# A change to a kernel

A Trainium2 kernel in raw Bass. Each change is traced through the code before it is run; then its result is given, and at the end why.

## The inputs

From the reference program:

~~~python
kernel_name = 'mk_decoder_preln_d1_seqx_r8_f1b4e3'
~~~

The reference program's inputs, by name, type and shape:

~~~text
x: float32 [32, 128, 128]
ctx_1024: float32 [32, 128, 128]
L0_attn_Wq: float32 [128, 128]
L0_attn_bq: float32 [128]
L0_attn_Wk: float32 [128, 128]
L0_attn_bk: float32 [128]
L0_attn_Wv: float32 [128, 128]
L0_attn_bv: float32 [128]
L0_attn_Wo: float32 [128, 128]
L0_attn_bo: float32 [128]
L0_xattn_Wq: float32 [128, 128]
L0_xattn_bq: float32 [128]
L0_xattn_Wk: float32 [128, 128]
L0_xattn_bk: float32 [128]
L0_xattn_Wv: float32 [128, 128]
L0_xattn_bv: float32 [128]
L0_ffn_centroids: float32 [8, 128]
L0_ffn_w1: float32 [8, 128, 512]
L0_ffn_b1: float32 [8, 512]
L0_ffn_w2: float32 [8, 512, 128]
L0_ffn_b2: float32 [8, 128]
L0_ffn_gamma: float32 [8, 128]
L0_ffn_beta: float32 [8, 128]
~~~

## The kernel

This version passes the check below. Parts that the changes do not touch are left out, as marked.

~~~python
import numpy as np
import concourse.bass as bass
from concourse import mybir
from contextlib import ExitStack
def preln_decoder_kernel(nc, T, out):
    F32 = mybir.dt.float32
    BF16 = mybir.dt.bfloat16
    I32 = mybir.dt.int32
    U32 = mybir.dt.uint32
    ALU = mybir.AluOpType
    ACT = mybir.ActivationFunctionType
    AX = mybir.AxisListType
    ds = bass.ds
    B, S, D = T["x"].shape
    E, _, F = T["w1"].shape
    H, HD = 16, 8
    G = 4
    NG = B // G
    GS = G * S
# ... lines 20 to 24 left out
    NTILE = B * S // 128 + E - 1
    NTC = NTILE + 1
# ... lines 27 to 29 left out
    SELF_SCALE = 1.0 / float(np.sqrt(D))
    HEAD_SCALE = 1.0 / float(np.sqrt(HD))
# ... lines 32 to 38 left out
    with ExitStack() as stack:
        def sb(name, shape, dt=F32):
            return stack.enter_context(nc.sbuf_tensor(name, shape, dt))
# ... lines 42 to 66 left out
        moments = [sb(f"moments_{i}", [128, G, 2]) for i in range(3)]
        var_eps = [sb(f"var_eps_{i}", [128, G]) for i in range(3)]
        rstd = [sb(f"rstd_{i}", [128, G]) for i in range(3)]
        centred = sb("centred", [128, GS])
# ... lines 71 to 98 left out
        x2 = sb("x2", [128, 2 * GS])
        feats = sb("feats", [128, GS])
        feats_t = sb("feats_t", [128, GS])
        var2 = sb("var2", [128, G])
        rstd2 = sb("rstd2", [128, G])
        pay = sb("pay", [128, G, PAY])
        aff = sb("aff", [128, B, E])
        aff_max = sb("aff_max", [128, G])
        aff_exp = sb("aff_exp", [128, G])
# ... lines 108 to 113 stand in the diff
        all_ones = sb("all_ones", [128, 128], BF16)
        tile_expert = sb("tile_expert", [128, NTC], I32)
        gather_idx = sb("gather_idx", [128, NTC], I32)
        scatter_idx = sb("scatter_idx", [128, NTC], I32)
        room = {"q": [q_stack[:, :].bitcast(F32), 0], "k": [k_stack[:, :].bitcast(F32), 0]}
        def carve(which, n, dt=F32):
            words = n if dt == F32 or dt == I32 else n // 2
            ap, at0 = room[which]
            room[which][1] = at0 + words
            assert at0 + words <= H * GS
            piece = ap[:, at0:at0 + words]
            return piece if dt == F32 else piece.bitcast(dt)
        ffn_row = [carve("q", PAY) for _ in range(RING)]
        ffn_row_t = [carve("k", D) for _ in range(2)]
        ffn_hid = [carve("q", F) for _ in range(2)]
        ffn_relu = [carve("q", F) for _ in range(2)]
        ffn_y = [carve("q", D) for _ in range(2)]
        ffn_out = [x_in[:, (E + n) * D:(E + n + 1) * D] for n in range(RING)]
        beta_cols = self_room[:, 0:E * 128]
# ... lines 133 to 138 stand in the diff
        s2_bank = ps("s2_bank", [128, 1024])
        pv_bank = ps("pv_bank", [128, 1024])
        self_bank = ps("self_bank", [128, 512])
        cross_bank = ps("cross_bank", [128, 512])
        hmax_bank = s1_bank[:, 512:576].bitcast(BF16)
        AFF = 896
        names = """x_loaded ctx_loaded qk_loaded vo_loaded cross_loaded ffn_loaded consts_made sel_made
            ln0_stats ln0_moments ln0_var ln0_rstd ln0_centred xn_ready
            ln1_stats ln1_moments ln1_var ln1_rstd ln1_centred xn2_ready
            ln2_stats ln2_moments ln2_var ln2_rstd ln2_centred feats_ready
            xn_transposed xn_t_ready q_done q_ready k_done k_ready v_done v_ready scores_done scores_ready
            topk_step neg_max_ready self_exp probs_ready inv_ready probs_n_ready probs_transposed probs_t_ready
            attn_done x_bo_ready x1_ready x1_bv_ready
            xn2_transposed xn2_t_ready xq_done xq_ready xq_rest_ready xq_part1 xq_split xq_stored xq_stacked
            ctx_transposed ctx_t_ready xk_done xk_ready xk_rest_ready xk_part1 xk_split xk_stored xk_stacked xv_done xv_ready ones_made
            s1_done s1_max hmax_step hmax_split hmax_transposed hmax_t_ready s2_done s2_exp pv_done
            wsum_inv_ready attended_ready x2_ready
# ... lines 156 to 162 stand in the diff
        s = {n: sem(n) for n in names}
        row_gathered = [sem(f"row_gathered_{r}") for r in range(RING)]
        row_scattered = [sem(f"row_scattered_{r}") for r in range(RING)]
        block = stack.enter_context(nc.Block())
        N_QK = 16 * 4
        N_VO = 16 * 4
        N_CROSS = 16 * 9
        N_FFN = 16 * (2 * E + 2)
        def wait_alone(eng, semaphore, n):
            eng.wait_ge(semaphore, n)
            if not isinstance(n, int):
                eng.nop(nofuse=True)
        def at(t, start, n, p=128):
            return t[0:p, ds(start, n)]
        def grouped(ap):
            return ap.rearrange("p (g n) -> p g n", g=G)
        def spread(ap, shape):
            return ap.to_broadcast(shape)
        def passes(eng, run):
            for g in range(-3, 2):
                run(g)
            with eng.Fori(2, NG - 4) as g:
                run(g)
            for g in range(NG - 4, NG + 1):
                run(g)
        def stages(g):
            if not isinstance(g, int):
                return True, True, True, True
# ... lines 191 to 196 stand in the diff
        eb = lambda ap: ap.rearrange("p (e b) -> p e b", b=B)
        chosen = carve("k", B * E)
        most = carve("k", B)
        counts = carve("k", 2 * E * B)
        running = carve("k", E * B)
        per_expert = carve("k", E)
        passed = carve("k", E * B)
        tiles_of = carve("k", E)
        tiles_end = carve("k", E)
        shift_of = carve("k", E)
        ones_f = carve("k", E * B)
        slot = carve("k", B)
# ... lines 209 to 215 stand in the diff
        expert_f = carve("k", NTC)
# ... lines 217 to 223 stand in the diff
                step[0] += 1
# ... lines 225 to 231 stand in the diff
            link(dve.tensor_tensor(be(chosen), aff[:, :, :], spread(most.rearrange("p (b a) -> p b a", a=1), [128, B, E]),
                                   ALU.is_equal))
            link(dve.tensor_scalar(per_expert, iota_f[:, 0:E], -1.0, float(E), ALU.mult, ALU.add))
            link(dve.tensor_tensor(be(chosen), be(chosen), spread(per_expert.rearrange("p (a e) -> p a e", a=1), [128, B, E]),
                                   ALU.mult))
            link(dve.tensor_reduce(most, be(chosen), AX.X, ALU.max))
            link(dve.tensor_tensor(onehot.rearrange("p (e b) -> p b e", b=B), be(chosen),
                                   spread(most.rearrange("p (b a) -> p b a", a=1), [128, B, E]), ALU.is_equal))
            dve.memset(ones_f, 1.0).then_inc(s["onehot_ready"], 1)
            dve.wait_ge(s["counts_done"], 1)
            link(dve.tensor_copy(counts, s1_bank[:, 0:2 * E * B]))
            total = counts[:, E * B:2 * E * B]
            dve.wait_ge(s["onehot_ready"], 1)
            link(dve.tensor_tensor_scan(running, ones_f, total, 0.0, ALU.mult, ALU.add))
            link(dve.tensor_reduce(per_expert, eb(total), AX.X, ALU.add))
            link(dve.tensor_scalar(chosen[:, 0:B], iota_f[:, 0:B], 128.0, None, ALU.mult))
            link(dve.tensor_tensor(eb(passed), spread(per_expert.rearrange("p (e a) -> p e a", a=1), [128, E, B]),
                                   spread(chosen[:, 0:B].rearrange("p (a b) -> p a b", a=1), [128, E, B]), ALU.is_gt))
            link(dve.tensor_reduce(tiles_of, eb(passed), AX.X, ALU.add))
            link(dve.tensor_tensor_scan(tiles_end, ones_f[:, 0:E], tiles_of, 0.0, ALU.mult, ALU.add))
            link(dve.tensor_tensor(shift_of, tiles_end, tiles_of, ALU.subtract))
            link(dve.scalar_tensor_tensor(shift_of, shift_of, 128.0, per_expert, ALU.mult, ALU.add))
            link(dve.tensor_tensor(shift_of, shift_of, eb(running)[:, :, B - 1], ALU.subtract))
            link(dve.tensor_tensor(running, running, total, ALU.subtract))
            link(dve.tensor_tensor(running, running, counts[:, 0:E * B], ALU.add))
            link(dve.tensor_tensor(eb(running), eb(running), spread(shift_of.rearrange("p (e a) -> p e a", a=1), [128, E, B]),
                                   ALU.add))
# ... lines 259 to 296 stand in the diff
                step(t // RING, t % RING)
            with eng.Fori(1, NTILE // RING) as i:
                for r in range(RING):
                    step(i, r)
            for t in range(NTILE // RING * RING, last):
                step(t // RING, t % RING)
        def tile(i, r, ahead):
            t = RING * i + r + ahead
            return t, (r + ahead) % RING, not isinstance(i, int) or 0 <= t < NTILE
        def expert_of(eng, t):
            col = tile_expert[0:1, t:t + 1] if isinstance(t, int) else tile_expert[0:1, ds(t, 1)]
# ... lines 308 to 320 stand in the diff
            pe.wait_ge(s["experts_ready"], 1)
            pe.wait_ge(s["b1_ready"], E)
            pe.wait_ge(s["w1_scaled"], E)
            def step(i, r):
                t, k, there = tile(i, r, 1)
                if there:
# ... lines 327 to 330 left out
                    pe.transpose(cross_bank[:, 0:128], ffn_row[k][:, 0:D], ident[:, :]).then_inc(s["row_transposed"], 1)
# ... lines 332 to 342 left out
                if there:
# ... lines 344 to 348 left out
                    for c in range(FC):
                        m = pe.matmul(bank[:, 0:D], ffn_relu[k % 2][:, c * 128:(c + 1) * 128],
                                      at(w2, e * (FC * D) + c * D, D), start=c == 0, stop=c == FC - 1)
                    m.then_inc(s["y_done"], 1)
            tiles(pe, step, -1, NTILE + 1)
        def ffn_vector(dve):
            def step(i, r):
                t, k, there = tile(i, r, 1)
                if there:
# ... lines 358 to 362 left out
                    dve.tensor_tensor(by_chunk(ffn_hid[k % 2]), by_chunk(s1_bank[:, (k % 2) * F:(k % 2 + 1) * F]),
                                      spread(at(b1_cols, e * FC, FC).rearrange("p (c a) -> p c a", a=1), [128, FC, 128]),
                                      ALU.add).then_inc(s["hid_ready"], 1)
                t, k, there = tile(i, r, 0)
                if there:
# ... lines 368 to 370 left out
                    dve.tensor_tensor(ffn_y[k % 2], bank[:, 0:D], at(b2_rows, e * D, D), ALU.add).then_inc(s["y_biased"], 1)
# ... lines 372 to 375 left out
                    dve.scalar_tensor_tensor(ffn_out[k], ffn_y[k % 2], ffn_row[k][:, 2 * D:2 * D + 1], ffn_row[k][:, D:2 * D],
                                             ALU.mult, ALU.add).then_inc(s["result_ready"], 1)
            tiles(dve, step, -1, NTILE)
        def ffn_scalar(act):
            def step(i, r):
                t, k, there = tile(i, r, 1)
                if there:
# ... lines 383 to 385 left out
                    act.activation(ffn_row_t[k % 2], cross_bank[:, 0:128], ACT.Copy).then_inc(s["row_t_ready"], 1)
                t, k, there = tile(i, r, 2)
                if there:
                    e = expert_of(act, t)
                    if not isinstance(i, int) or t >= 2:
                        act.wait_ge(s["hid_done"], t - 1)
                    act.activation(ffn_w1[k % 2], at(w1, e * F, F), ACT.Copy).then_inc(s["w1_picked"], 1)
                t, k, there = tile(i, r, 0)
                if there:
                    act.wait_ge(s["hid_ready"], t + 1)
# ... lines 396 to 410 stand in the diff
                    pool.indirect_dma_start(out=ffn_row[k], out_offset=None, in_=rows,
                                            in_offset=bass.IndirectOffsetOnAxis(ap=gather_idx[:, t:t + 1].bitcast(U32), axis=0))\
                        .then_inc(row_gathered[k], 16)
                if old >= 0:
                    pool.indirect_dma_start(out=out_rows,
                                            out_offset=bass.IndirectOffsetOnAxis(ap=scatter_idx[:, old:old + 1].bitcast(U32), axis=0),
# ... lines 417 to 422 left out
        def _(sp):
            def load_x(g):
                sp.dma_start(grouped(at(x_in, (g % 4) * GS, GS)),
# ... lines 426 to 440 left out
            def store(g, name, parts, scratch, reads):
                for a in range(NPART):
# ... lines 443 to 446 left out
                    sp.dma_start(scratch[:, a, :, :], parts[:, a, :]).then_inc(s[name + "_stored"], 16)
            def stack_parts(g, name, scratch, stacked, pieces):
# ... lines 449 to 453 left out
                for row, a, n in pieces:
                    src = scratch[:, a:a + n, :, :].rearrange("h c d t -> (c d) h t")
                    dst = stacked[row * HD:(row + n) * HD, ds(half(g) * H * GS, H * GS)]
                    sp.dma_start(dst.rearrange("p (h t) -> p h t", h=H), src).then_inc(s[name + "_stacked"], 16)
            def load_biases():
                wait_alone(sp, s["attn_done"], NG)
                wait_alone(sp, s["x_bo_ready"], NG)
                sp.dma_start(b1_cols[:, :], T["b1_t"]).then_inc(s["ffn_loaded"], 16)
                sp.dma_start(b2_rows, T["b2"].rearrange("e d -> (e d)").partition_broadcast(128)).then_inc(s["ffn_loaded"], 16)
            def run(g):
                has_f, has_c, has_e, has_s = stages(g)
                if isinstance(g, int) and g + 5 < NG:
# ... lines 466 to 469 left out
                if not isinstance(g, int) or 0 <= g + 1 < NG:
                    stack_parts(g + 1, "xk", k_scratch, k_stack, K_PIECES)
                    stack_parts(g + 1, "xq", q_scratch, q_stack, Q_PIECES)
                if not isinstance(g, int) or 0 < g + 3 < NG:
# ... lines 474 to 478 left out
                if isinstance(g, int) and g == NG - 3:
                    load_biases()
                if has_f:
                    wait_alone(sp, s["pay_ready"], g)
# ... lines 483 to 487 left out
            def load_ffn():
                for e in range(E):
                    sp.dma_start(at(w1, e * F, F), T["w1"][e, :, :]).then_inc(s["ffn_loaded"], 16)
                    sp.dma_start(at(w2, e * FC * D, FC * D).rearrange("p (c d) -> p c d", c=FC),
                                 T["w2"][e, :, :].rearrange("(c p) d -> p c d", c=FC)).then_inc(s["ffn_loaded"], 16)
            for g in range(-3, NG - 5):
# ... lines 494 to 496 left out
            with sp.Fori(NG - 5, NG - 3) as g:
                run(g)
            for g in range(NG - 3, NG):
                run(g)
            run(NG)
        def norm_stats(dve, n, src, base, g, ready, count):
# ... lines 503 to 505 left out
            for b in range(G):
                dve.bn_stats(stats[n][:, b, :], at(src, base + b * S, S)).then_inc(s[f"ln{n}_stats"], 1)
        def norm_moments(dve, n, g):
            for b in range(G):
                wait_alone(dve, s[f"ln{n}_stats"], G * g + b + 1)
                dve.bn_aggr(moments[n][:, b, :], stats[n][:, b, :]).then_inc(s[f"ln{n}_moments"], 1)
            dve.wait_ge(s[f"ln{n}_moments"], G * g + G)
            dve.tensor_scalar(var_eps[n][:, :], moments[n][:, :, 1], EPS, None, ALU.add).then_inc(s[f"ln{n}_var"], 1)
        def norm_rstd(pool, n, g):
            wait_alone(pool, s[f"ln{n}_var"], g + 1)
            pool.tensor_tensor(rstd[n][:, :], var_eps[n][:, :], minus_half[:, :], ALU.pow).then_inc(s[f"ln{n}_rstd"], 1)
        def norm_apply(pool, n, g, src, centred_buf, dst, done):
            shape = [128, G, S]
            pool.tensor_tensor(grouped(centred_buf), grouped(src), spread(moments[n][:, :, 0:1], shape),
                               ALU.subtract).then_inc(s[f"ln{n}_centred"], 1)
            wait_alone(pool, s[f"ln{n}_centred"], g + 1)
            wait_alone(pool, s[f"ln{n}_rstd"], g + 1)
            pool.tensor_tensor(grouped(dst), grouped(centred_buf),
                               spread(rstd[n][:, :].rearrange("p (g a) -> p g a", a=1), shape),
                               ALU.mult).then_inc(s[done], 1)
        @block.gpsimd
        def _(pool):
# ... lines 528 to 534 left out
            def later_constants():
                pool.memset(head_sel[:, :, :], 0.0).then_inc(s["consts_made"], 1)
                pool.memset(xv[:, :], 1.0).then_inc(s["ones_made"], 1)
                pool.memset(hmax_parts[:, :], 0.0).then_inc(s["ones_made"], 1)
                pool.memset(earlier[:, :], 1.0).then_inc(s["consts_made"], 1)
                pool.memset(all_ones[:, :], 1.0).then_inc(s["consts_made"], 1)
                pool.iota(iota_i[:, :], pattern=[[1, 128]], base=0, channel_multiplier=0).then_inc(s["consts_made"], 1)
                pool.iota(place_i[:, :], pattern=[[0, 1]], base=1, channel_multiplier=1).then_inc(s["consts_made"], 1)
                wait_alone(pool, s["consts_made"], 10)
# ... lines 544 to 549 stand in the diff
                    if i > 0:
                        wait_alone(pool, s["sel_made"], i)
                    pool.affine_select(out=head_sel[:, :, :], in_=head_sel[:, :, :], compare_op=ALU.not_equal, fill=1.0,
                                       base=-H * i, pattern=[[-1, H], [0, 128]], channel_multiplier=1)\
                        .then_inc(s["sel_made"], 1)
            def split_rest(g, name, full, rest, parts):
                wait_alone(pool, s[name + "_ready"], 2 * g + 2)
                if name == "xq":
                    wait_alone(pool, s["xk_split"], g + 1)
                elif later(g, 1):
                    wait_alone(pool, s["xq_split"], g)
                pool.tensor_tensor(rest[:, :], full[:, :], parts[:, 0, :], ALU.subtract).then_inc(s[name + "_rest_ready"], 1)
            def split_last(g, name, rest, parts):
                wait_alone(pool, s[name + "_part1"], g + 1)
                pool.tensor_tensor(parts[:, 2, :], rest[:, :], parts[:, 1, :], ALU.subtract).then_inc(s[name + "_split"], 1)
            def add_attended(g, j):
                n = G * g + j
                wait_alone(pool, s["attended_ready"], n + 1)
                pool.tensor_tensor(at(x2, half(g) * GS + j * S, S), at(x1_bv, (g % 4) * GS + j * S, S),
                                   attended[:, (j % 2) * S:(j % 2 + 1) * S], ALU.add).then_inc(s["x2_ready"], 1)
            def first_norm(h):
# ... lines 571 to 575 left out
                norm_apply(pool, 0, h, at(x_in, (h % 4) * GS, GS), centred[:, :], xn[:, :], "xn_ready")
            def scale_w1(e):
                wait_alone(pool, s["b1_done"], e + 1)
                pool.tensor_scalar(w1[:, e * F:(e + 1) * F], w1[:, e * F:(e + 1) * F], gamma_t[:, e:e + 1], 1.0,
                                   ALU.mult, ALU.mult).then_inc(s["w1_scaled"], 1)
            def run(g):
                has_f, has_c, has_e, has_s = stages(g)
                f, e, h = g - 1, g + 2, g + 3
                if isinstance(g, int) and g == NG - 1:
# ... lines 585 to 589 left out
                if has_f:
                    add_attended(f, 3)
                if not isinstance(g, int) or 0 <= e - 1 < NG:
                    split_last(e - 1, "xq", rest, xq_parts)
                if has_e:
                    if later(e, 1):
                        wait_alone(pool, s["x1_ready"], e)
                    pool.tensor_tensor(grouped(x_bo[:, :]), grouped(at(x_in, (e % 4) * GS, GS)),
                                       spread(bo_rows[:, :].rearrange("p (a n) -> p a n", a=1), [128, G, S]),
                                       ALU.add).then_inc(s["x_bo_ready"], 1)
                    split_rest(e, "xk", xk, rest, xk_parts)
                if has_c:
                    if later(g, 2):
                        wait_alone(pool, s["pay_ready"], g - 1)
                    add_attended(g, 0)
                if has_e:
                    split_last(e, "xk", rest, xk_parts)
                if has_f:
# ... lines 608 to 624 stand in the diff
                    wait_alone(pool, s["rstd2_step"], 3 * f + 2)
                    pool.tensor_scalar(var2[:, :], rstd2[:, :], 1.0, EPS, ALU.mult, ALU.add).then_inc(s["rstd2_step"], 1)
                    wait_alone(pool, s["rstd2_step"], 3 * f + 3)
# ... lines 628 to 634 stand in the diff
                    add_attended(g, 2)
                if isinstance(g, int) and g == NG - 1:
                    for expert in range(E // 2, E):
                        scale_w1(expert)
                if has_e:
                    pool.tensor_tensor(grouped(at(x1_bv, (e % 4) * GS, GS)), grouped(x1[:, :]),
                                       spread(xbv_rows[:, :].rearrange("p (a n) -> p a n", a=1), [128, G, S]),
                                       ALU.add).then_inc(s["x1_bv_ready"], 1)
                if has_f:
                    wait_alone(pool, s["rstd2_ready"], f + 1)
                    pool.tensor_tensor(pay[:, :, 0:D], grouped(feats[:, :]),
                                       spread(rstd2[:, :].rearrange("p (g a) -> p g a", a=1), [128, G, S]),
                                       ALU.mult).then_inc(s["pay_ready"], 1)
                if not isinstance(g, int) or h + 1 < NG:
# ... lines 649 to 660 left out
        def _(dve):
# ... lines 662 to 665 left out
            def topk(g, r):
                for b in range(G):
# ... lines 668 to 670 left out
                    elif r > 0:
                        wait_alone(dve, s["topk_step"], 32 * g + 8 * (r - 1) + 4 + b + 1)
                    dve.max(best8[:, b, r, :], at(src, b * S, S)).then_inc(s["topk_step"], 1)
                for b in range(G):
                    src = scores if r == 0 else left
                    wait_alone(dve, s["topk_step"], 32 * g + 8 * r + b + 1)
                    dve.match_replace(at(left, b * S, S), best8[:, b, r, :], at(src, b * S, S), TAKEN)\
# ... lines 678 to 684 left out
            def hmax_split(g, j):
# ... lines 686 to 689 left out
                parts = [hmax_parts[:, i * 128 + a * H:i * 128 + (a + 1) * H] for a in range(2)]
                maxima = neg_hmax[:, i * H:(i + 1) * H]
                dve.tensor_copy(parts[0], maxima).then_inc(s["hmax_step"], 1)
                dve.wait_ge(s["hmax_step"], n + 1)
                dve.tensor_tensor(parts[1], maxima, parts[0], ALU.subtract).then_inc(s["hmax_split"], 1)
            def normalise(g, j):
# ... lines 696 to 702 left out
                dve.tensor_tensor(attended[:, i * S:(i + 1) * S].rearrange("p (h d) -> p h d", d=HD), pv[:, :, 0:HD],
                                  spread(wsum_inv[:, :].rearrange("p (h a) -> p h a", a=1), [128, H, HD]),
                                  ALU.mult).then_inc(s["attended_ready"], 1)
            def next_maxima(g, j, u):
                g2, j2 = (g, j + 1) if j + 1 < G else (g + 1, 0)
                if isinstance(g2, int) and not 0 <= g2 < NG:
# ... lines 709 to 713 left out
            def expert_bias(g, n):
                if isinstance(g, int) and NG - 2 <= g < NG:
                    expert = (g - (NG - 2)) * (E // 2) + n
# ... lines 717 to 720 left out
                    dve.tensor_tensor(place, self_bank[:, 0:F].rearrange("p (c n) -> p c n", c=FC)[:, :, 0], place, ALU.add).then_inc(s["b1_ready"], 1)
            def run(g):
                has_f, has_c, has_e, has_s = stages(g)
                f, e, h = g - 1, g + 2, g + 3
                if isinstance(g, int) and g == NG - 2:
                    dve.wait_ge(s["attn_done"], NG)
                    dve.tensor_copy(beta_cols.rearrange("p (e n) -> p e n", e=E),
                                    spread(beta_t[:, :].rearrange("p (e a) -> p e a", a=1), [128, E, 128]))\
                       .then_inc(s["beta_made"], 1)
                if not isinstance(g, int) or h + 1 < NG:
                    first_norm(h + 1)
                if isinstance(g, int) and g == -3:
                    dve.wait_ge(s["vo_loaded"], N_VO)
                    dve.tensor_copy(bv_cols[:, :], spread(bv_col[:, 0:1], [128, 128])).then_inc(s["bv_made"], 1)
                    dve.wait_ge(s["wvo_done"], 1)
                    dve.tensor_copy(wvo_t[:, :], cross_bank[:, 0:D]).then_inc(s["wvo_ready"], 1)
                    dve.tensor_copy(bvo_rows[:, :], cross_bank[:, D:2 * D]).then_inc(s["wvo_ready"], 1)
# ... lines 738 to 740 left out
                if has_f:
                    normalise(f, 3)
                if has_e:
# ... lines 744 to 746 left out
                    dve.tensor_scalar(neg_max[:, :], best8[:, :, 0, 0], -SELF_SCALE, None, ALU.mult)\
# ... lines 748 to 752 left out
                if has_e:
# ... lines 754 to 756 left out
                    for b in range(G):
                        dve.wait_ge(s["self_exp"], G * e + b + 1)
                        dve.scalar_tensor_tensor(at(probs, b * S, S), at(left, b * S, S), TAKEN, at(expd, b * S, S),
                                                 ALU.is_equal, ALU.mult, accum_out=prob_sum[:, b:b + 1])\
# ... lines 761 to 766 left out
                    for b in range(G):
                        dve.tensor_scalar(at(probs_n, b * S, S), at(probs, b * S, S), prob_inv[:, b:b + 1], 0.0,
                                          ALU.mult, ALU.max).then_inc(s["probs_n_ready"], 1)
                expert_bias(g, 0)
                if has_c:
                    normalise(g, 0)
                    next_maxima(g, 1, 0)
                if has_f:
                    norm_stats(dve, 2, x2, half(f) * GS, f, "x2_ready", G * g)
# ... lines 776 to 781 stand in the diff
                    dve.wait_ge(s["attn_done"], e + 1)
                    dve.wait_ge(s["x_bo_ready"], e + 1)
                    if later(e, 1):
                        dve.wait_ge(s["x1_bv_ready"], e)
                    dve.tensor_tensor(x1[:, :], cross_bank[:, :], x_bo[:, :], ALU.add).then_inc(s["x1_ready"], 1)
                    norm_stats(dve, 1, x1, 0, e, "x1_ready", e + 1)
# ... lines 788 to 796 left out
                if has_s:
# ... lines 798 to 801 left out
                    dve.tensor_tensor(grouped(at(v, half(h) * GS, GS)), grouped(self_bank[:, :]),
                                      spread(bvo_rows[:, :].rearrange("p (a n) -> p a n", a=1), [128, G, S]),
                                      ALU.add).then_inc(s["v_ready"], 1)
                if has_f:
# ... lines 806 to 816 left out
                if has_f:
# ... lines 818 to 827 left out
                if has_f:
                    dve.wait_ge(s["aff_exp_ready"], g)
                    dve.tensor_scalar(aff_den[:, :], aff_exp[:, :], 1.0, None, ALU.add).then_inc(s["aff_den_ready"], 1)
                expert_bias(g, 3)
                if has_f:
# ... lines 833 to 839 left out
        def _(act):
# ... lines 841 to 847 left out
            def evacuate(dst, bank, done, count, ready, bias=None):
                act.wait_ge(s[done], count)
                if bias is None:
                    act.activation(dst, bank, ACT.Copy).then_inc(s[ready], 1)
                else:
                    act.activation(dst, bank, ACT.Identity, bias=bias_cols[:, bias:bias + 1]).then_inc(s[ready], 1)
            def exps(g, j, u):
# ... lines 855 to 858 left out
                act.activation(weights[:, u, :], s2_bank[:, (u % 2) * GS:(u % 2 + 1) * GS], ACT.Exp,
                               scale=HEAD_SCALE).then_inc(s["s2_exp"], 1)
# ... lines 861 to 865 left out
            def part0(g, name, parts, bias):
                act.activation(parts[:, 0, :], cross_bank[:, :], ACT.Identity, bias=bias_cols[:, bias:bias + 1])\
                   .then_inc(s[name + "_ready"], 1)
            def part1(g, name, rest, parts):
                act.wait_ge(s[name + "_rest_ready"], g + 1)
                act.activation(parts[:, 1, :], rest[:, :], ACT.Copy).then_inc(s[name + "_part1"], 1)
            def run(g):
                has_f, has_c, has_e, has_s = stages(g)
                e, h = g + 2, g + 3
                def step(n, before, after):
# ... lines 876 to 879 left out
                    after()
                    g2, j2 = (g, n // 2 + 1) if n // 2 + 1 < G else (g + 1, 0)
                    if n % 2 == 1 and has_c and not (isinstance(g2, int) and not 0 <= g2 < NG):
                        hmax_out(g2, j2)
                def context():
# ... lines 885 to 887 left out
                    if has_e:
                        evacuate(ctx_t[:, :], cross_bank[:, :], "ctx_transposed", e + 1, "ctx_t_ready")
                def keys_and_weights():
                    if not isinstance(g, int) or 0 <= e - 1 < NG:
                        part1(e - 1, "xq", rest, xq_parts)
                    if has_e:
# ... lines 894 to 896 left out
                        evacuate(xk[:, :], cross_bank[:, :], "xk_done", e + 1, "xk_ready", 3)
# ... lines 898 to 901 left out
                        for b in range(G):
                            act.activation(at(expd, b * S, S), at(scores, b * S, S), ACT.Exp, bias=neg_max[:, b:b + 1],
                                           scale=SELF_SCALE).then_inc(s["self_exp"], 1)
                def values():
                    if has_e:
# ... lines 907 to 909 left out
                        act.activation(at(xv, (e % 4) * G * H * HC, G * H * HC)
                                       .rearrange("p (n c) -> p n c", c=HC)[:, :, 0:HD],
                                       cross_bank[:, :].rearrange("p (n c) -> p n c", c=HD), ACT.Copy)\
# ... lines 913 to 919 left out
                def probs_out():
                    if has_e:
                        evacuate(probs_t[:, :], cross_bank[:, :], "probs_transposed", e + 1, "probs_t_ready")
# ... lines 923 to 931 left out
                def feats_out():
                    if has_f:
                        evacuate(feats_t[:, :], cross_bank[:, :], "feats_transposed", g, "feats_t_ready")
                def xn2_out():
                    if has_e:
                        evacuate(xn2_t[:, :], cross_bank[:, :], "xn2_transposed", e + 1, "xn2_t_ready")
                def cross_queries():
                    if has_e:
# ... lines 940 to 942 left out
                        evacuate(xq[:, :], cross_bank[:, :], "xq_done", e + 1, "xq_ready", 2)
                        part0(e, "xq", xq_parts, 2)
                def affinity_exp():
                    if has_f:
# ... lines 947 to 949 left out
                        act.activation(aff_exp[:, :], aff_max[:, :], ACT.Exp, scale=-1.0).then_inc(s["aff_exp_ready"], 1)
# ... lines 951 to 965 left out
        def _(pe):
            def transposed(src, bank, g, ready, count, done):
                pe.wait_ge(s[ready], count)
                for b in range(G):
                    m = pe.transpose(bank[:, b * S:(b + 1) * S], src(b), ident[:, :])
                m.then_inc(s[done], 1)
# ... lines 972 to 974 left out
            def stack_at(g, j, h):
                return half(g) * H * GS + h * GS + j * S
            def s1(g, j, u):
# ... lines 978 to 985 left out
                for i in range(4):
                    o = stack_at(g, j, 4 * u + i)
                    m = pe.matmul(s1_bank[:, (u % 2) * GS + i * S:(u % 2) * GS + (i + 1) * S], at(q_stack, o, S),
                                  at(k_stack, o, S), start=True, stop=True)
                m.then_inc(s["s1_done"], 1)
            def s2(g, j, u):
# ... lines 992 to 996 left out
                for i in range(4):
                    o = stack_at(g, j, 4 * u + i)
                    to = s2_bank[:, (u % 2) * GS + i * S:(u % 2) * GS + (i + 1) * S]
                    pe.matmul(to, at(k_stack, o, S), at(q_stack, o, S), start=True, stop=False)
# ... lines 1001 to 1008 left out
            def pv(g, j, u):
# ... lines 1010 to 1017 left out
                for i in range(4):
                    h = u * 4 + i
                    m = pe.matmul(pv_bank[:, (j % 2) * 512 + h * HC:(j % 2) * 512 + (h + 1) * HC],
                                  weights[:, u, i * S:(i + 1) * S],
                                  at(xv, (g % 4) * G * H * HC + (j * H + h) * HC, HC), start=True, stop=True)
                m.then_inc(s["pv_done"], 1)
            def run(g):
                has_f, has_c, has_e, has_s = stages(g)
                e, h, f = g + 2, g + 3, g - 1
                def step(n, before, after):
# ... lines 1028 to 1030 left out
                    ahead = not isinstance(g2, int) or 0 <= g2 < NG
                    if has_c and u == 0:
                        s2(g, j, u)
                        s2(g, j, u + 1)
                    if ahead and has_c:
                        for w in (u, u + 1):
                            s1(g2, j2, w)
# ... lines 1038 to 1046 stand in the diff
                        pv(g, j, u + 1)
                def context():
                    if isinstance(g, int) and g == -2:
                        pe.wait_ge(s["cross_loaded"], N_CROSS)
                        pe.wait_ge(s["wvo_ready"], 2)
                    if has_e:
                        pe.wait_ge(s["ctx_loaded"], 16 * (e + 1))
                        if later(e, 1):
                            pe.wait_ge(s["xq_ready"], 2 * e)
                        transposed(lambda b: ctx_in[:, b * S:(b + 1) * S], cross_bank, e, "consts_made", 10,
                                   "ctx_transposed")
                def cross_keys():
                    if has_e:
                        project(cross_bank, xwk_t, ctx_t, "ctx_t_ready", e + 1, "xk_done")
                def cross_values():
                    if has_e:
                        pe.wait_ge(s["xk_ready"], 2 * e + 2)
                        for b in range(G):
                            m = pe.matmul(cross_bank[:, b * D:(b + 1) * D], ctx_t[:, b * S:(b + 1) * S], xwv_t[:, :],
# ... lines 1066 to 1075 left out
                def probs_rows():
                    if has_e:
                        pe.wait_ge(s["xv_ready"], e + 1)
                        transposed(lambda b: probs_n[:, b * S:(b + 1) * S], cross_bank, e, "probs_n_ready", G * e + G,
                                   "probs_transposed")
                def attention():
                    if has_e:
                        pe.wait_ge(s["probs_t_ready"], e + 1)
                        pe.wait_ge(s["v_ready"], e + 1)
                        for b in range(G):
                            m = pe.matmul(cross_bank[:, b * D:(b + 1) * D], probs_t[:, b * S:(b + 1) * S],
                                          at(v, half(e) * GS + b * D, D), start=True, stop=True)
# ... lines 1088 to 1095 left out
                        for b in range(G):
                            m = pe.matmul(self_bank[:, b * S:(b + 1) * S], q_t[:, b * S:(b + 1) * S],
                                          k_t[:, b * S:(b + 1) * S], start=True, stop=True)
                        m.then_inc(s["scores_done"], 1)
                def feats_rows():
                    if has_f:
                        if has_e:
# ... lines 1103 to 1109 stand in the diff
                        pe.wait_ge(s["scores_ready"], h + 1)
                        if isinstance(h, int) and h == 0:
                            pe.wait_ge(s["wvo_ready"], 2)
                        for b in range(G):
                            m = pe.matmul(self_bank[:, b * D:(b + 1) * D], xn_t[:, b * S:(b + 1) * S], wvo_t[:, :],
                                          start=True, stop=True)
                        m.then_inc(s["v_done"], 1)
                def affinities():
                    if has_f:
# ... lines 1119 to 1125 left out
                def xn2_rows():
                    if has_e:
                        pe.wait_ge(s["x1_ready"], e + 1)
                        if has_f:
                            pe.wait_ge(s["feats_t_ready"], f + 1)
                        transposed(lambda b: xn2[:, b * S:(b + 1) * S], cross_bank, e, "xn2_ready", e + 1,
                                   "xn2_transposed")
                def cross_queries():
                    if has_e:
                        project(cross_bank, xwq_t, xn2_t, "xn2_t_ready", e + 1, "xq_done")
                def expert_bias(n):
                    if isinstance(g, int) and NG - 2 <= g < NG:
                        expert = (g - (NG - 2)) * (E // 2) + n
# ... lines 1139 to 1152 left out
                if isinstance(g, int) and g == -3:
                    pe.wait_ge(s["vo_loaded"], N_VO)
                    pe.matmul(cross_bank[:, 0:D], wv[:, :], wo_t[:, :], start=True, stop=True)
                    pe.wait_ge(s["bv_made"], 1)
                    pe.matmul(cross_bank[:, D:2 * D], bv_cols[:, :], wo_t[:, :], start=True, stop=True)\
# ... lines 1158 to 1201 left out
~~~

## The check

Each version is built for the chip and then run in the instruction-level simulator with its race detector on. The run must end, and the outputs must be finite and agree with the reference within bounds. A version can fail by a data race, a semaphore race, a deadlock, NaN or inf, wrong values, a read of memory that it has not written, or a refusal by the build. The simulator fills memory that was never written with NaN and refuses most reads of bytes that still belong to an earlier tile.

## Change 1, to the kernel above

~~~diff
--- before.py
+++ after.py
@@ -108,6 +108,7 @@
         aff_den = sb("aff_den", [128, G])
         iota_i = sb("iota_i", [128, 128], I32)
         iota_f = sb("iota_f", [128, 128])
+        iota_bf = sb("iota_bf", [128, 128], BF16)
         place_i = sb("place_i", [128, 1], I32)
         place_f = sb("place_f", [128, 1])
         earlier = sb("earlier", [128, 128], BF16)
@@ -133,6 +134,7 @@
         ffn_w1 = [self_room[:, E * 128 + n * F:E * 128 + (n + 1) * F] for n in range(2)]
         b2_rows = x_in[:, 0:E * D]
         lo_hot = carve("k", B * 128, BF16)
+        apart = self_room[:, 8 * GS:8 * GS + 8 * 128]
         hi_hot = carve("k", B * 2 * NTC, BF16)
         onehot = carve("k", E * B, BF16)
         s1_bank = ps("s1_bank", [128, 1024])
@@ -156,7 +158,7 @@
             feats_transposed feats_t_ready aff_done aff_ready aff_max_ready aff_exp_ready aff_den_ready alpha_ready
             rstd2_step rstd2_ready base_ready pay_ready pay_stored bv_made xk_zeroed xq_zeroed wvo_done wvo_ready
             beta_made b1_done b1_ready w1_scaled iota_made
-            route_step onehot_ready counts_done slots_ready tok_done tok_ready experts_ready
+            route_step onehot_ready counts_done slots_ready lo_ready apart_ready lo_hot_made tok_done tok_ready experts_ready
             row_transposed row_t_ready hid_done hid_ready w1_picked relu_ready
             y_done y_biased result_ready
             """.split()
@@ -191,6 +193,10 @@
             return 0 <= g - 1, 0 <= g < NG, 0 <= g + 2 < NG, g + 3 < NG
         def half(g):
             return g % 2
+        def last_group(g):
+            return isinstance(g, int) and g == NG - 1
+        def feats_count(f):
+            return f + G if last_group(f) else f + 1
         def later(g, first):
             return not isinstance(g, int) or g >= first
         be = lambda ap: ap.rearrange("p (b e) -> p b e", e=E)
@@ -209,7 +215,8 @@
         slot_i = carve("k", B, I32)
         hi_i = carve("k", B, I32)
         lo_i = carve("k", B, I32)
-        hi_f = carve("k", B)
+        hi_bf = carve("k", B, BF16)
+        neg_lo = carve("k", B)
         lo_f = carve("k", B)
         hi_eq = carve("k", B * NTC, BF16)
         after = carve("k", NTC * E)
@@ -217,7 +224,10 @@
         token_f = carve("k", NTC)
         empty_f = carve("k", NTC)
         index_f = carve("k", NTC)
-        LO_CHUNK = 8
+        ACT_CHUNK = 8
+        DVE_LO = B - ACT_CHUNK
+        col = lambda ap: ap.rearrange("p (b a) -> p b a", a=1)
+        row = lambda ap: ap.rearrange("p (a n) -> p a n", a=1)
         def route_vector(dve):
             step = [0]
             def link(ins):
@@ -225,7 +235,7 @@
                 ins.then_inc(s["route_step"], 1)
                 dve.wait_ge(s["route_step"], step[0])
             dve.wait_ge(s["aff_ready"], NG)
-            dve.wait_ge(s["iota_made"], 4)
+            dve.wait_ge(s["iota_made"], 5)
             dve.wait_ge(s["attended_ready"], B)
             dve.wait_ge(s["s2_done"], 4 * B)
             link(dve.tensor_reduce(most, aff[:, :, :], AX.X, ALU.max))
@@ -259,38 +269,35 @@
             link(dve.tensor_tensor(running, running, onehot, ALU.mult))
             link(dve.tensor_reduce(slot, running.rearrange("p (e b) -> p b e", b=B), AX.X, ALU.add))
             link(dve.tensor_copy(slot_i, slot))
+            link(dve.tensor_scalar(lo_i, slot_i, 127, None, ALU.bitwise_and))
+            dve.tensor_scalar(neg_lo, lo_i, -1.0, None, ALU.mult).then_inc(s["lo_ready"], 1)
+            dve.tensor_copy(lo_f, lo_i).then_inc(s["lo_ready"], 1)
             link(dve.tensor_scalar(hi_i, slot_i, 7, None, ALU.logical_shift_right))
-            link(dve.tensor_scalar(lo_i, slot_i, 127, None, ALU.bitwise_and))
-            link(dve.tensor_copy(hi_f, hi_i))
-            link(dve.tensor_copy(lo_f, lo_i))
-            col = lambda ap: ap.rearrange("p (b a) -> p b a", a=1)
-            row = lambda ap: ap.rearrange("p (a n) -> p a n", a=1)
-            link(dve.tensor_tensor(hi_eq.rearrange("p (b n) -> p b n", b=B), spread(row(iota_f[:, 0:NTC]), [128, B, NTC]),
-                                   spread(col(hi_f), [128, B, NTC]), ALU.is_equal))
+            link(dve.tensor_copy(hi_bf, hi_i))
+            link(dve.tensor_tensor(hi_eq.rearrange("p (b n) -> p b n", b=B), spread(row(iota_bf[:, 0:NTC]), [128, B, NTC]),
+                                   spread(col(hi_bf), [128, B, NTC]), ALU.is_equal))
             parts = hi_hot.rearrange("p (b k n) -> p b k n", b=B, k=2)
             heq = hi_eq.rearrange("p (b n) -> p b n", b=B)
             dve.tensor_scalar(parts[:, :, 0, :], heq, place_f[:, 0:1], None, ALU.mult).then_inc(s["slots_ready"], 1)
-            dve.tensor_tensor(parts[:, :, 1, :], heq, spread(col(iota_f[:, 0:B]), [128, B, NTC]), ALU.mult)\
+            dve.tensor_tensor(parts[:, :, 1, :], heq, spread(col(iota_bf[:, 0:B]), [128, B, NTC]), ALU.mult)\
                .then_inc(s["slots_ready"], 1)
-            for b in range(0, B, LO_CHUNK):
-                dve.tensor_tensor(lo_hot[:, b * 128:(b + LO_CHUNK) * 128].rearrange("p (b n) -> p b n", b=LO_CHUNK),
-                                  spread(row(iota_f[:, :]), [128, LO_CHUNK, 128]),
-                                  spread(col(lo_f[:, b:b + LO_CHUNK]), [128, LO_CHUNK, 128]),
+            dve.wait_ge(s["lo_ready"], 2)
+            for b in range(DVE_LO):
+                dve.tensor_scalar(lo_hot[:, b * 128:(b + 1) * 128], iota_bf[:, :], lo_f[:, b:b + 1], None,
                                   ALU.is_equal).then_inc(s["slots_ready"], 1)
+            dve.wait_ge(s["tok_done"], 1)
+            link(dve.tensor_copy(token_f, self_bank[:, 0:NTC]))
+            link(dve.tensor_scalar(index_f, self_bank[:, NTC:2 * NTC], float(S), -1.0, ALU.mult, ALU.add))
+            link(dve.tensor_tensor(index_f, token_f, index_f, ALU.add))
+            dve.tensor_scalar(gather_idx[:, :], index_f, 0.0, None, ALU.max).then_inc(s["tok_ready"], 1)
+            link(dve.tensor_scalar(empty_f, token_f, 0.5, float(2 * B * S), ALU.is_lt, ALU.mult))
+            dve.tensor_tensor(scatter_idx[:, :], empty_f, index_f, ALU.add).then_inc(s["tok_ready"], 1)
             link(dve.tensor_tensor(after.rearrange("p (t e) -> p t e", e=E), spread(col(iota_f[:, 0:NTC]), [128, NTC, E]),
                                    spread(row(tiles_end), [128, NTC, E]), ALU.is_ge))
             link(dve.tensor_reduce(expert_f, after.rearrange("p (t e) -> p t e", e=E), AX.X, ALU.add))
             link(dve.tensor_scalar(expert_f, expert_f, float(E - 1), None, ALU.min))
             dve.tensor_copy(tile_expert[:, :], expert_f).then_inc(s["experts_ready"], 1)
-            dve.wait_ge(s["tok_done"], 1)
-            link(dve.tensor_copy(token_f, self_bank[:, 0:NTC]))
-            link(dve.tensor_scalar(empty_f, token_f, 0.5, float(2 * B * S), ALU.is_lt, ALU.mult))
-            link(dve.tensor_scalar(index_f, self_bank[:, NTC:2 * NTC], float(S), -1.0, ALU.mult, ALU.add))
-            link(dve.tensor_tensor(token_f, token_f, index_f, ALU.add))
-            link(dve.tensor_scalar(index_f, token_f, 0.0, None, ALU.max))
-            dve.tensor_copy(gather_idx[:, :], index_f).then_inc(s["tok_ready"], 1)
-            link(dve.tensor_tensor(empty_f, empty_f, token_f, ALU.add))
-            dve.tensor_copy(scatter_idx[:, :], empty_f).then_inc(s["tok_ready"], 1)
+            dve.wait_ge(s["experts_ready"], 1)
             ffn_vector(dve)
         def tiles(eng, step, first, last):
             for t in range(first, RING):
@@ -308,13 +315,15 @@
             return eng.value_load(col, min_val=0, max_val=E - 1)
         def ffn_tensor(pe):
             pe.wait_ge(s["onehot_ready"], 1)
-            pe.wait_ge(s["iota_made"], 4)
+            pe.wait_ge(s["iota_made"], 5)
             pe.matmul(s1_bank[:, 0:E * B], earlier[:, :], onehot, start=True, stop=True)
             pe.matmul(s1_bank[:, E * B:2 * E * B], all_ones[:, :], onehot, start=True, stop=True)\
               .then_inc(s["counts_done"], 1)
             for b in range(B):
-                if b % LO_CHUNK == 0:
-                    pe.wait_ge(s["slots_ready"], 3 + b // LO_CHUNK)
+                if b < DVE_LO:
+                    pe.wait_ge(s["slots_ready"], 3 + b)
+                elif (b - DVE_LO) % ACT_CHUNK == 0:
+                    pe.wait_ge(s["lo_hot_made"], 1 + (b - DVE_LO) // ACT_CHUNK)
                 m = pe.matmul(self_bank[:, 0:2 * NTC], lo_hot[:, b * 128:(b + 1) * 128],
                               hi_hot[:, b * 2 * NTC:(b + 1) * 2 * NTC], start=b == 0, stop=b == B - 1)
             m.then_inc(s["tok_done"], 1)
@@ -396,15 +405,25 @@
                     if not isinstance(i, int) or t >= 2:
                         act.wait_ge(s["y_done"], t - 1)
                     act.activation(ffn_relu[k % 2], ffn_hid[k % 2], ACT.Relu).then_inc(s["relu_ready"], 1)
+            act.wait_ge(s["lo_ready"], 1)
+            for b in range(DVE_LO, B):
+                act.activation(apart[:, (b % 8) * 128:(b % 8 + 1) * 128], iota_f[:, :], ACT.Square,
+                               bias=neg_lo[:, b:b + 1]).then_inc(s["apart_ready"], 1)
+                if (b + 1) % ACT_CHUNK == 0:
+                    act.wait_ge(s["apart_ready"], b + 1 - DVE_LO)
+                    act.activation(lo_hot[:, (b + 1 - ACT_CHUNK) * 128:(b + 1) * 128], apart[:, 0:ACT_CHUNK * 128], ACT.Relu,
+                                   bias=1.0, scale=-1.0).then_inc(s["lo_hot_made"], 1)
             act.wait_ge(s["experts_ready"], 1)
             act.wait_ge(s["w1_scaled"], E)
             tiles(act, step, -2, NTILE)
         def ffn_pool(pool):
             wait_alone(pool, s["s2_done"], 4 * B)
-            wait_alone(pool, s["tok_ready"], 2)
             wait_alone(pool, s["pay_stored"], 16 * NG)
+            wait_alone(pool, s["tok_ready"], 1)
             for t in range(NTILE + RING):
                 k, old = t % RING, t - RING
+                if old == 0:
+                    wait_alone(pool, s["tok_ready"], 2)
                 if old >= 0:
                     pool.wait_ge(s["result_ready"], old + 1)
                 if t < NTILE:
@@ -544,6 +563,7 @@
                 pool.affine_select(out=earlier[:, :], in_=earlier[:, :], compare_op=ALU.is_gt, fill=0.0, base=0,
                                    pattern=[[1, 128]], channel_multiplier=-1).then_inc(s["iota_made"], 1)
                 pool.tensor_copy(iota_f[:, :], iota_i[:, :]).then_inc(s["iota_made"], 1)
+                pool.tensor_copy(iota_bf[:, :], iota_i[:, :]).then_inc(s["iota_made"], 1)
                 pool.tensor_copy(place_f[:, :], place_i[:, :]).then_inc(s["iota_made"], 1)
                 pool.memset(pay[:, :, 2 * D:PAY], 0.0).then_inc(s["iota_made"], 1)
                 for i in range(2):
@@ -608,17 +628,19 @@
                     norm_rstd(pool, 2, f)
                     if later(f, 1):
                         wait_alone(pool, s["feats_transposed"], f)
-                    norm_apply(pool, 2, f, at(x2, half(f) * GS, GS), centred[:, :], feats[:, :], "feats_ready")
+                    if not last_group(f):
+                        norm_apply(pool, 2, f, at(x2, half(f) * GS, GS), centred[:, :], feats[:, :], "feats_ready")
                 if has_e:
                     norm_rstd(pool, 1, e)
                     if later(e, 1):
                         wait_alone(pool, s["xn2_transposed"], e)
                     if has_f:
-                        wait_alone(pool, s["feats_ready"], f + 1)
+                        wait_alone(pool, s["feats_ready"], feats_count(f))
                     norm_apply(pool, 1, e, x1[:, :], centred[:, :], xn2[:, :], "xn2_ready")
                 if has_c:
                     add_attended(g, 1)
                 if has_f:
+                    wait_alone(pool, s["ln2_rstd"], f + 1)
                     pool.tensor_tensor(var2[:, :], rstd[2][:, :], rstd[2][:, :], ALU.mult).then_inc(s["rstd2_step"], 1)
                     wait_alone(pool, s["rstd2_step"], 3 * f + 1)
                     pool.tensor_tensor(rstd2[:, :], var2[:, :], moments[2][:, :, 1], ALU.mult).then_inc(s["rstd2_step"], 1)
@@ -628,7 +650,7 @@
                     pool.tensor_tensor(rstd2[:, :], var2[:, :], minus_half[:, :], ALU.pow).then_inc(s["rstd2_ready"], 1)
                     if later(f, 1):
                         wait_alone(pool, s["pay_stored"], 16 * f)
-                    wait_alone(pool, s["feats_ready"], f + 1)
+                    wait_alone(pool, s["feats_ready"], feats_count(f))
                     pool.tensor_tensor(pay[:, :, D:2 * D], grouped(at(x2, half(f) * GS, GS)), grouped(feats[:, :]),
                                        ALU.add).then_inc(s["base_ready"], 1)
                 if has_c:
@@ -776,6 +798,14 @@
                     if later(f, 1):
                         dve.wait_ge(s["rstd2_ready"], f)
                     norm_moments(dve, 2, f)
+                if has_f and last_group(f):
+                    dve.wait_ge(s["feats_transposed"], f)
+                    dve.wait_ge(s["base_ready"], f)
+                    dve.wait_ge(s["pay_ready"], f)
+                    dve.wait_ge(s["ln2_rstd"], f + 1)
+                    for b in range(G):
+                        dve.tensor_scalar(at(feats, b * S, S), at(x2, half(f) * GS + b * S, S), moments[2][:, b, 0:1],
+                                          rstd[2][:, b:b + 1], ALU.subtract, ALU.mult).then_inc(s["feats_ready"], 1)
                 if has_c:
                     next_maxima(g, 1, 2)
                 if has_e:
@@ -1038,9 +1068,9 @@
                     if has_c and u == 2:
                         s2(g, j, u)
                         s2(g, j, u + 1)
+                    after()
                     if has_c:
                         pv(g, j, u)
-                    after()
                     if ahead and u == 2 and has_c:
                         hmax_rows(g2, j2)
                     if has_c:
@@ -1103,7 +1133,7 @@
                             pe.wait_ge(s["x1_ready"], e + 1)
                         if isinstance(g, int) and g == NG - 1:
                             pe.wait_ge(s["xq_ready"], 2 * NG)
-                        transposed(lambda b: feats[:, b * S:(b + 1) * S], cross_bank, f, "feats_ready", f + 1,
+                        transposed(lambda b: feats[:, b * S:(b + 1) * S], cross_bank, f, "feats_ready", feats_count(f),
                                    "feats_transposed")
                 def self_values():
                     if has_s:
~~~

### Trace

1. The diff in order:
   - `iota_bf`, 256 bytes per partition.
   - `apart`, words 8*GS onward of `self_room`.
   - Semaphores `lo_ready`, `apart_ready`, `lo_hot_made`.
   - `last_group` and `feats_count`.
   - `hi_f` becomes `hi_bf`, and `neg_lo` is carved from k.
   - `ACT_CHUNK`, `DVE_LO`; `iota_made` is awaited at 5.
   - Slot arithmetic, lo_hot production, index arithmetic and expert order on the Vector engine.
   - New PE waits for `lo_hot`.
   - Square/Relu construction on ScalarE.
   - `tok_ready` waits split on Pool.
   - A fifth `iota_made` producer.
   - The last group's `feats` moves from Pool to Vector, with four increments.
   - PE `after()` moves ahead of `pv(g, j, u)`.

2. Sizes. S=128 and D=128 follow from the tile shapes, with GS=512. The counts matmuls fill `s1_bank[:, 0:2*E*B]`, consistent with B=32 and E=8, so NG=8, NTC=40. These are taken as working numbers. The k room is 8192 words. `lo_hot` takes 2048, `hi_hot` 1280, `hi_eq` 640, `counts` 512, `after` 320, and the rest about 2000. The net addition is B/2=16 words, so the assert holds.

3. Does `iota_made` reach 5 before use? Pool issues the affine select of `earlier`, then `iota_f`, `iota_bf`, `place_f` and the `pay` memset: five. Vector and PE both wait for 5, so `iota_bf` is written. Its values to 127, `hi_bf` up to 40 and places up to 128 are exact in bf16.

4. Slot arithmetic. `lo_i` is linked before `neg_lo` and `lo_f` read it. Those two increment `lo_ready` to 1 and 2 from one engine in queue order. ScalarE waits for 1 and reads only `neg_lo`; Vector waits for 2 before reading `lo_f` as a scalar. The Trainium skill's Vector engine page warns that a scalar made by the instruction just before is read stale without a semaphore; `dve.wait_ge(s["lo_ready"], 2)` supplies it.

5. Values of the ScalarE part. `DVE_LO` = 24, so b runs 24..31 and `(b % 8)` fills slots 0..7 of `apart`. Square gives (n-lo)^2. At b=31 the wait is `apart_ready` 8, exactly the eight increments, then Relu(1-x) gives 1 at x=0 and 0 for every integer square above it. ACTIVATE applies `func(scale*in+bias)`, so signs agree. The only chunk is one, so `apart` is never rewritten.

6. Could `apart` or this part of `lo_hot` still have another user? Before `lo_ready`, Vector waited for `attended_ready` B and `s2_done` 4*B, after all self attention and every use of `k_stack`. `beta_cols` and `ffn_w1` end at 1024+2F=2048 words with F=512, below 4096. The declaration of `self_room` and its other pieces are left out, so its length cannot be confirmed.

7. PE. `slots_ready` gets 2 from `hi_hot`, then one per b for 0..23. At b=0 PE needs 3, at b=12 it needs 15, at b=23 it needs 26, the total. At b=24 it needs `lo_hot_made` 1. ScalarE produces that without awaiting `tok_done` or `experts_ready`, so there is no cycle. `start=b == 0` and `stop=b == B - 1` still enclose one accumulation group.

8. Indices. `index_f` = token + S*column - 1. `gather_idx` clamps it from below at 0, `scatter_idx` adds 2*B*S for empty places; the arithmetic equals the old form because `index_f` is no longer overwritten by the clamp. `tok_ready` 1 is `gather_idx`, 2 is `scatter_idx`, in queue order. Pool gathers after 1 and asks for 2 at `old == 0`, before the first scatter.

9. Is `self_bank` reused before its reads end? Both reads are linked and precede `experts_ready`, which PE awaits before expert work. Vector's own load of `tile_expert` follows `dve.wait_ge(s["experts_ready"], 1)`.

10. Last feats, f=7, in run(8). Pool has made 7 increments of `feats_ready`; Vector adds 4, total 11 = f+G. PE and Pool await 11. Can the new increments meet an older wait? PE's wait for 7 precedes `feats_transposed` 7, and Pool's wait for 7 precedes `base_ready` 7; Vector waits for both first. The `pay_ready` wait also protects the old `feats` from being overwritten. `moments` is covered by the `ln2_moments` wait, `rstd` by `ln2_rstd` f+1.

11. Does that close a circle? Pool in run(8) does `add_attended(f, 3)`, then `norm_rstd`, needing `ln2_var` 8, which Vector issued in `norm_moments` before the new waits. Pool only awaits `feats_ready` later, at base. The removed `norm_apply` held the `ln2_rstd` wait; a new `wait_alone(pool, s["ln2_rstd"], f + 1)` precedes the `var2` product. Loop values of g are not ints, so the `Fori` trips keep Pool's path. `ln2_centred` ends at 7 and no printed line awaits 8.

12. The PE move. Before, order was pv(u), after, hmax_rows, pv(u+1); now after, pv(u), hmax_rows, pv(u+1). Could `after()` wait on something needing pv(u)? `attended` for j needs all heads, hence also pv(u+1), which already followed. The rewrite of `weights[:, u, :]` for the next j belongs to a later step on ScalarE, behind this step's evacuations. `hmax_out` follows `after()` on ScalarE as well, while `hmax_rows` was already behind PE's `after()`. s1 and s2 keep their place. A bank used by `after()` and by pv(u) would equally be used by pv(u+1), already later. The step's dispatcher is left out.

13. Operands: the `feats` operation is SBUF with two fp32 [P,1] scalars; the one-hot is bf16 with one scalar; Pool touches no PSUM. `bias=1.0` on Relu needs an immediate or constant form; the Trainium skill allows immediates.

14. No fault was met. The riskiest access is Vector's write of the last `feats`, closed by the waits for `feats_transposed`, `base_ready` and `pay_ready` at f. Remaining doubt lies in the unseen layout of `self_room` and in the moved `after()`. The forecast is a pass.

Verdict before the run: it passes the check (chance of passing: 82 in 100).

### Result

The version passed the check.

## Why change 1 passed

A near version failed with a data race:

~~~text
RaceCondition: Single-core race (core 0)
READ(tile_expert) without proper synchronization with prior op WRITE(tile_expert) which is DVE instruction #938, but this READ is only synchronized with DVE instructions through #937.
Prior Instruction I-3231 : DVE TensorCopy wait:S[route_step]>=33 out=[dt.int32@tile_expert_set:[[40, 128], [1, 40]]] in=[dt.float32@k_stack_set+6480:[[8192, 128], [1, 40]]]  update:S[experts_ready]++1
Current Instruction I-3233 : DVE TensorLoad out=[R[DVE_tmp_load_tile_expert_3232]] in=[dt.int32@tile_expert_set:[[40, 1], [1, 1]]] 
~~~

From that version to this one:

~~~diff
--- before.py
+++ after.py
@@ -298,4 +298,5 @@
             link(dve.tensor_scalar(expert_f, expert_f, float(E - 1), None, ALU.min))
             dve.tensor_copy(tile_expert[:, :], expert_f).then_inc(s["experts_ready"], 1)
+            dve.wait_ge(s["experts_ready"], 1)
             ffn_vector(dve)
         def tiles(eng, step, first, last):
~~~

The easiest break is the new tail of `route_vector`. The index arithmetic now runs first, and `dve.tensor_copy(tile_expert[:, :], expert_f)` is the last instruction before `ffn_vector(dve)`. That copy does not go through `link`, and `ffn_vector` needs `e`, which `expert_of` obtains by `eng.value_load` from `tile_expert`. `dve.wait_ge(s["experts_ready"], 1)` holds the load back until the copy has incremented the semaphore.

The near version lacks only this line. Its message names the pair: I-3231, the DVE TensorCopy that writes `tile_expert` and increments `experts_ready`, and I-3233, the DVE TensorLoad that reads it. The load is synchronized through #937, while the copy is #938.

In the kernel before the change, the same unlinked copy was followed by `tok_done` and several `link` steps on `route_step`. Waits on those later Vector increments covered the copy; moving it last removed them.

The deciding rule comes from the message: issue on the same engine does not order the load after the write. The skill's Vector page likewise says that a same-engine read after write is not safe by itself, and gives a semaphore as one cure. Two other counts can be checked in the printed lines: `slots_ready` reaches 26 and `feats_ready` 11.

On a chip. No chip run of this version is shown, and a pass in the simulator leaves that open.

The trace in hindsight. The forecast was right. Step 9 decided it: it placed Vector's load of `tile_expert` behind `dve.wait_ge(s["experts_ready"], 1)`, the line whose absence the near version's run punishes. Step 14 ranked the last `feats` write as riskiest instead; no run shown tests that write without its waits. Step 2's sizes agree with the message's 40 columns and row of 8192. Step 6 rested on the left-out layout of `self_room`, and step 12 on left-out `pv` and ScalarE waits. The pass settles both for the simulator only.

To carry over. When a reordering makes an unlinked write the last instruction before same-engine code that loads it into a register, check for a wait on that write's own semaphore. The `link` waits that used to follow it no longer protect it.
